# A change to a kernel

A Trainium2 kernel in raw Bass. Each change is traced through the code before it is run; then its result is given, and at the end why.

## The inputs

From the reference program:

~~~python
kernel_name = 'mk_hybrid_d1_jaxref_r8_0e676f'
~~~

The reference program's inputs, by name, type and shape:

~~~text
L0_attn_a_hidden_states: float32 [16, 256, 128]
L0_attn_a_in_proj_w: float32 [4864, 128]
L0_attn_a_in_proj_b: float32 [4864]
L0_attn_a_conv_w: float32 [2304, 4]
L0_attn_a_dt_bias: float32 [32]
L0_attn_a_A_log: float32 [32]
L0_attn_a_L: float32 [32, 15]
L0_attn_a_D: float32 [32]
L0_attn_a_norm_w: float32 [2048]
L0_attn_a_out_proj_w: float32 [128, 2048]
L0_attn_a_out_proj_b: float32 [128]
L0_attn_b_gate_W: float32 [1152, 128]
L0_attn_b_value_W: float32 [128, 128]
L0_attn_b_gamma: float32 [128]
L0_attn_b_beta: float32 [128]
L0_ffn_Wq: float32 [128, 128]
L0_ffn_bq: float32 [128]
L0_ffn_Wk: float32 [128, 128]
L0_ffn_bk: float32 [128]
L0_ffn_Wv: float32 [128, 128]
L0_ffn_bv: float32 [128]
L0_ffn_Wo: float32 [128, 128]
L0_ffn_bo: float32 [128]
L0_ffn_gW: float32 [128, 8]
L0_ffn_gb: float32 [8]
L0_ffn_W1: float32 [8, 128, 256]
L0_ffn_b1: float32 [8, 256]
L0_ffn_W2: float32 [8, 256, 128]
L0_ffn_b2: float32 [8, 128]
L0_ffn_ln1_g: float32 [128]
L0_ffn_ln1_b: float32 [128]
L0_ffn_ln2_g: float32 [128]
L0_ffn_ln2_b: float32 [128]
~~~

## The kernel

This version passes the check below. Parts that the changes do not touch are left out, as marked.

~~~python
import numpy as np
import concourse.bass as bass
from concourse import mybir
from concourse.alu_op_type import AluOpType as ALU
from contextlib import ExitStack
F32 = mybir.dt.float32
BF16 = mybir.dt.bfloat16
ACT = mybir.ActivationFunctionType
AX = mybir.AxisListType
P = 128
BATCH, T, HID = 16, 256, 128
NT = T // P
H, HD, NS, NLV_W, KCONV = 32, 64, 128, 15, 4
DIM = H * HD
NF = DIM // P
CONV = DIM + 2 * NS
NLV = T.bit_length() - 1
QT = 32
NQ = P // QT
NODES = QT - 1
LOW = QT.bit_length() - 1
HG = 8
NSML = H * (1 + NLV + 1)
OFF_MASK, OFF_NODE = 0, QT
NHI = 3
OFF_HIGH, OFF_TOP = 3 * H, 3 * H + 3 * NHI * NT
R_LOW, R_HIGH = QT + 3 * NODES, OFF_TOP + 3
NH, AD, FF, NE = 16, 8, 256, 8
SLOTROWS = 96
ROW_MAX = 9 * AD
SHIFTS = (-32, -16, -4, -1, 1, 4, 16, 32)
NG = len(SHIFTS) + 1
MAXSH = max(SHIFTS)
EPS = 1e-5
NEG = -1e30
UNITS = [(t, hg) for t in range(NT) for hg in range(H // HG)]
NU = len(UNITS)
N2 = NF // 2
PTS = 5
XS = 6
ATTS = 4
def bc(ap, axis, n):
    dims = [list(d) for d in ap.ap]
    dims.insert(axis, [0, n])
    return bass.AP(tensor=ap.tensor, offset=ap.offset, ap=dims)
def dram(ap, offset, dims):
    return bass.AP(tensor=ap.tensor, offset=ap.offset + offset, ap=dims)
def node_row(k, j):
    return sum(QT >> (i + 1) for i in range(k)) + j
def high_row(t, node):
    return OFF_HIGH + 3 * (NHI * t + node)
def shape_constants():
    c = {}
    c["ident"] = np.eye(P, dtype=np.float32)
    c["tri"] = np.triu(np.ones((P, P), np.float32))
    low = np.zeros((P, NQ, P), np.float32)
# ... lines 57 to 76 left out
    before = np.zeros((P, NE, NE), np.float32)
# ... lines 78 to 81 left out
PERIOD = """
# ... lines 83 to 111 left out
START = """
"""
SILU_SET = ("silu", "zact", "mix")
EXP_SET = {"gates": (2, 3, 4), "wexp": range(NU), "exps": range(NH // 4), "tail": (5,), "outp": (1,)}
def hop_words(text):
    for word in text.split():
        name, rest = word.split(".")
        step, n = rest.split("+")
        yield name[:-1], int(name[-1]), int(step), int(n)
def order():
    period = list(hop_words(PERIOD))
    runs = [(what, lay, n, step) for what, lay, step, n in hop_words(START) if n < BATCH]
# ... lines 124 to 128 left out
    for what, lay, n, step in runs:
# ... lines 130 to 135 left out
def banks_of(what, lay, n, k):
    if what == "gates":
        return 0, (0, 1, 2, 0, 1, 0, 0)[k]
    if what == "place":
        return 0, 1
    if what in ("conv", "zgate"):
        return 0, 2
    if what in ("qk", "xt"):
        return 0, 1
    if what == "weigh":
        return 0, 2 * (1 + UNITS[k][0])
    if what == "sum":
        return 0, 1
    if what == "ssq":
        return 0, int(k == 0)
    if what == "outp":
        return 0, int(k == 0)
    if what == "experts":
        return 1, int(k < 2)
    if what in ("up", "down"):
        return 1, 2 if what == "up" else 1
    if what == "mix":
        return 1, (0, 2)[k] if k < 2 else int(k <= NG + 2 - 1) if k < NG + 2 else int(k == NG + 2)
    return 1, {"fn": (0, 1), "q": (1, 1), "v": (1,), "smax": (4,) * 4, "maxt": (1,), "es": (4,) * 4,
               "ep": (1,) * 4, "tail": (2, 1, 1, 0, 1, 1, 0)}.get(what, (0,) * 9)[k]
def build(nc, d, out):
    hops = order()
    bank_at, nth, uses, seen_hops = {}, {}, [0] * 8, {}
    turn = [0, 0]
    for hop in hops:
        ring, n = banks_of(*hop)
        for j in range(n):
            b = 4 * ring + turn[ring] % 4
            bank_at[hop, j] = (b, uses[b])
            turn[ring] += 1
            uses[b] += 1
        key = (hop[0], hop[3])
# ... lines 173 to 175 left out
    with ctx:
        def sb(name, shape, dt=F32):
            return ctx.enter_context(nc.sbuf_tensor(name, shape, dt))
        def sem(name):
            return ctx.enter_context(nc.semaphore(name))
# ... lines 181 to 183 left out
        consts = gates_consts
        def load(name, shape, src, dt=F32):
            t = sb("c_" + name, shape, dt)
            consts.append((t[tuple(slice(None) for _ in shape)], src))
            return t
        def row_bc(ap, n):
            return dram(ap, 0, [[0, P], [1, n]])
# ... lines 191 to 194 left out
        ident = load("ident", [P, P], d["ident"])
        tri = load("tri", [P, P], d["tri"])
        head_ind = load("head_ind", [P, H], d["head_ind"])
        consts = conv_consts
        b_in = load("b_in", [P, 2 * NF + 2], d["in_b_cols"])
        conv_w = load("conv_w", [P, NF + 2, KCONV], d["conv_cols"])
        consts = in_consts
        w_in = load("w_in", [P, DIM + CONV], d["in_wT"])
        d_skip = load("d_skip", [P, H], row_bc(d["D"], H))
        consts = rest_consts
        w_out = load("w_out", [P, NF, HID], d["out_wT"])
        norm_w = load("norm_w", [P, NF], d["norm_cols"])
        b_out = load("b_out", [P, HID], row_bc(d["out_b"], HID))
        before = load("before", [P, NE * NE], d["before"])
        w_q, w_k, w_v, w_o = (load(n, [P, P], d[n]) for n in ("Wq", "Wk", "Wv", "Wo"))
        b_q, b_k = (load(n, [P, 1], d[n]) for n in ("bq", "bk"))
        b_v, b_o, ln1_g, ln1_b, ln2_g, ln2_b, mix_g, mix_b = (
            load(n, [P, HID], row_bc(d[n], HID))
            for n in ("bv", "bo", "ln1_g", "ln1_b", "ln2_g", "ln2_b", "gamma", "beta"))
        w_gate = load("w_gate", [P, NE], d["gW"])
        b_gate = load("b_gate", [P, NE], row_bc(d["gb"], NE))
        w_1 = load("w_1", [P, NE, FF], d["W1"])
        b_1 = load("b_1", [P, NE * FF // P], d["b1_cols"])
        w_2 = load("w_2", [P, NE * FF // P, HID], d["W2"])
        b_2 = load("b_2", [NE, HID], d["b2"])
        w_mix = load("w_mix", [P, NG * HID], d["gate_WT"])
        w_val = load("w_val", [P, HID], d["value_WT"])
        x_b = [sb(f"x_{i}", [P, NT, HID]) for i in range(XS)]
        xn_a = sb("xn_a", [P, NT, HID])
        xnT_a = sb("xnT_a", [P, T])
        SPL = sb("SPL", [P, NT, NSML])
        Z = sb("Z", [P, NF, T])
        at = 3 * NT * NSML + 3 * NT * H
        work = sb("work", [P, at + NT * 3 * NLV * H // 2])
        U, W1t, W2t = (work[:, k * NT * NSML:(k + 1) * NT * NSML].rearrange("p (i c) -> p i c", i=NT) for k in range(3))
        CL = W1t[:, :, 0:NLV * H].rearrange("p i (l h) -> p i l h", h=H)
        at = 3 * NT * NSML
        g_t, gr, ln_dt = (work[:, at + k * NT * H:at + (k + 1) * NT * H].rearrange("p (i h) -> p i h", i=NT)
                          for k in range(3))
        at += 3 * NT * H
        c_parts = work[:, at:at + NT * 3 * NLV * H // 2].bitcast(BF16).rearrange("p (i a c) -> p i a c", i=NT, a=3)
        xs_b = [work[:, (3 + 2 * k) * T:(5 + 2 * k) * T].rearrange("p (k t) -> p k t", k=2) for k in range(3)]
        bc_pair = work[:, 9 * T:11 * T].rearrange("p (k t) -> p k t", k=2)
# ... lines 238 to 245 left out
        X = sb("X", [P, NT, DIM])
# ... lines 247 to 259 left out
        eps_col = sb("eps_col", [P, 1])
        src_b = [sb(f"src{i}", [P, NT, HID]) for i in range(2)]
        srcT_b = [sb(f"srcT{i}", [P, T]) for i in range(2)]
        qkf = sb("qkf", [P, 2, T])
        qparts = sb("qparts", [P, 3, T], BF16)
        q_stack = sb("q_stack", [SLOTROWS, NH, T], BF16)
        k_stack = sb("k_stack", [SLOTROWS, NH, T], BF16)
        V9 = sb("V9", [P, NT, NH, 32])
        nmax = sb("nmax", [P, NT, NH])
        nmax_bf = sb("nmax_bf", [P, NT, NH], BF16)
        maxT = sb("maxT", [NH, T], BF16)
        pt_b = [sb(f"pt{i}", [P, 2, T]) for i in range(PTS)]
        O_sb = sb("O_sb", [P, 4, T])
        rden = sb("rden", [P, NT, NH])
        attnT = sb("attnT", [P, T])
        x1_b = [sb(f"x1_{i}", [P, NT, HID]) for i in range(2)]
        x1T_b = [sb(f"x1T_{i}", [P, T]) for i in range(2)]
        gate_l = sb("gate_l", [P, NT, NE])
        gate_e = sb("gate_e", [P, NT, NE])
        gate_s = sb("gate_s", [P, NT])
        w_e_b = [sb(f"w_e{i}", [P, NT, NE]) for i in range(2)]
        w_eT = sb("w_eT", [NE, T])
        hid_b = [[sb(f"hid{i}_{k}", [P, 2, T]) for k in range(2)] for i in range(2)]
        xs_first, bc_first = [hid_b[0][0], hid_b[0][1], hid_b[1][0]], hid_b[1][1]
        ff_b = [sb(f"ff{i}", [P, NT, HID]) for i in range(2)]
        gate_gq = [[f[:, :, :].rearrange("p i c -> p (i c)")[:, k * NT * NE * NE:(k + 1) * NT * NE * NE].rearrange(
            "p (i a b) -> p i a b", i=NT, a=NE) for k in range(2)] for f in ff_b]
        o_flat = O_sb[:, :, :].rearrange("p g t -> p (g t)")
        v_ext, mix_acc = o_flat[:, 0:T + 2 * MAXSH], o_flat[:, 2 * T:3 * T]
        st_a, mv_a, rs_a = sb("lnst_a", [P, NT, 6]), sb("lnmv_a", [P, NT, 2]), sb("lnrs_a", [P, NT])
        st_b = [sb(f"lnst{i}", [P, NT, 6]) for i in range(4)]
        mv_b = [sb(f"lnmv{i}", [P, NT, 2]) for i in range(4)]
        rs_b = [sb(f"lnrs{i}", [P, NT]) for i in range(4)]
        var_eps = sb("var_eps", [P, NT])
        neg_half = sb("neg_half", [P, NT])
        ps = [ctx.enter_context(nc.psum_tensor(f"ps{'AB'[i // 4]}{i % 4}", [P, 512], F32)) for i in range(8)]
        lvl_scr = nc.dram_tensor("lvl_scr", [3, NLV, T, H], BF16)[:, :, :, :]
        qk_scrd = [nc.dram_tensor(f"qk_scr{i}", [NH, ROW_MAX, T], BF16)[:, :, :] for i in range(2)]
        filled = [sem(f"filled{i}") for i in range(8)]
        drained = [sem(f"drained{i}") for i in range(8)]
# ... lines 300 to 324 left out
        def bank(hop, j=0):
            b, u = bank_at[hop, j]
            return ps[b], b, u
        def full(hop, j=0):
            b, u = bank_at[hop, j]
            return filled[b], u + 1
        def empty(hop, j=0):
            b, u = bank_at[hop, j]
            return drained[b], u + 1
        roots = {}
        for hop in hops:
# ... lines 336 to 338 left out
        for hop in hops:
# ... lines 340 to 342 left out
        for hop in hops:
# ... lines 344 to 348 left out
        def attn_hop(what, k, u):
            return attn_order[what, k][u]
        attn_order = {}
        for hop in hops:
            attn_order.setdefault((hop[0], hop[3]), []).append(hop)
        def tile_index(n, t, hg, s):
            return 17 * n + sum(1 + t_ for t_, _ in UNITS[:UNITS.index((t, hg))]) + s
        def att_free(a):
            n, i = divmod(a, 17)
            if i < 12:
                u = next(k for k in range(NU) if tile_index(0, *UNITS[k], UNITS[k][0]) >= i)
                return full(("sum", 0, n, u))
            if i < 15:
                return sq_done, 3 * n + (i - 12) + 1
            return full(("ssq", 0, n, 0)) if i == 15 else (ms_ready, n + 1)
        def pt_free(a):
            u, i = divmod(a, 16)
            g = i // 4
            return full(attn_hop("ep", g, u))
        class Own:
            def __init__(self, s):
                self.s, self.n = s, 0
            def step(self):
                self.n += 1
                return self.s, 1
            def now(self):
                return self.s, self.n
# ... lines 376 to 393 left out
        NLOADS = len(lvl_loads)
        def conv_tiles(k):
            return [NF, NF + 1] if k == 0 else [2 * k - 2, 2 * k - 1]
        def tap_count(n, c):
            return (NF + 2) * n + (c + 3 if c < NF else c - NF + 1)
        def silu_count(n, f2):
            return (N2 + 1) * n + (f2 + 2)
        def conv_pair(n, f2):
            if n == 0:
                return bc_first if f2 < 0 else xs_first[f2 % 3]
            return bc_pair if f2 < 0 else xs_b[f2 % 3]
# ... lines 405 to 463 left out
        def _(e):
            e.wait_ge(gates_loaded, 16 * len(gates_consts))
            for hop in hops:
                what, lay, n, k = hop
                if what == "gates" and k == 1:
# ... lines 469 to 472 left out
                    e.transpose(t[:, 0:P], xn_a[:, 0, :], ident[:, :])
                    e.transpose(t[:, P:T], xn_a[:, 1, :], ident[:, :]).then_inc(filled[b], 1)
                elif what == "gates" and k == 2:
                    e.wait_ge(*empty(("gates", 0, n, 1)))
# ... lines 477 to 592 left out
                elif what == "outp" and k < NT:
# ... lines 594 to 602 left out
                    if k == 1:
# ... lines 604 to 608 left out
                        e.matmul(ts[:, T + 1:T + 2], ssq[:, P:T], share[:, :], start=True, stop=True,
                                 skip_group_check=True).then_inc(ms_ready, 1)
                elif what == "fn" and k == 1:
                    t, b, u = bank(hop)
# ... lines 613 to 615 left out
                    e.transpose(t[:, 0:P], src_b[lay][:, 0, :], ident[:, :])
                    e.transpose(t[:, P:T], src_b[lay][:, 1, :], ident[:, :]).then_inc(filled[b], 1)
                elif what == "q":
                    t, b, u = bank(hop)
# ... lines 620 to 687 left out
                elif what == "tail" and k == 1:
# ... lines 689 to 692 left out
                    e.transpose(t[:, 0:P], ff_b[lay][:, 0, :], ident[:, :])
                    e.transpose(t[:, P:T], ff_b[lay][:, 1, :], ident[:, :]).then_inc(filled[b], 1)
                elif what == "tail" and k == 2:
                    t, b, u = bank(hop)
# ... lines 697 to 701 left out
                elif what == "tail" and k == 4:
                    t, b, u = bank(hop)
                    e.wait_ge(x1_ready, nth[hop] + 1)
                    if u:
                        e.wait_ge(drained[b], u)
                    e.transpose(t[:, 0:P], x1_b[lay][:, 0, :], ident[:, :])
                    e.transpose(t[:, P:T], x1_b[lay][:, 1, :], ident[:, :]).then_inc(filled[b], 1)
                elif what == "tail" and k == 5:
                    t, b, u = bank(hop)
                    e.wait_ge(*empty(("tail", lay, n, 4)))
                    if u:
                        e.wait_ge(drained[b], u)
                    e.matmul(t[:, 0:NE], x1T_b[lay][:, 0:P], w_gate[:, :], start=True, stop=True)
                    e.matmul(t[:, NE:2 * NE], x1T_b[lay][:, P:T], w_gate[:, :], start=True, stop=True).then_inc(filled[b], 1)
                elif what == "experts" and k == 0:
                    t, b, u = bank(hop)
                    e.wait_ge(we_ready, nth[hop] + 1)
                    if u:
                        e.wait_ge(drained[b], u)
                    e.transpose(t[0:NE, 0:P], w_e_b[lay][:, 0, :], ident[:, :])
                    e.transpose(t[0:NE, P:T], w_e_b[lay][:, 1, :], ident[:, :]).then_inc(filled[b], 1)
                elif what == "experts" and k == 1:
                    t, b, u = bank(hop)
                    e.wait_ge(*empty(("experts", lay, n, 0)))
                    if u:
                        e.wait_ge(drained[b], u)
                    e.matmul(t[:, 0:P], w_eT[:, 0:P], b_2[:, :], start=True, stop=True)
                    e.matmul(t[:, P:T], w_eT[:, P:T], b_2[:, :], start=True, stop=True).then_inc(filled[b], 1)
                elif what == "up":
                    for j in range(2):
                        t, b, u = bank(hop, j)
                        if u:
                            e.wait_ge(drained[b], u)
                        e.matmul(t[:, 0:T], w_1[:, k, j * P:(j + 1) * P], x1T_b[lay][:, :],
                                 start=True, stop=True).then_inc(filled[b], 1)
                elif what == "down":
                    t, b, u = bank(hop)
                    hb = hid_b[lay][k % 2]
                    e.wait_ge(*empty(("up", lay, n, k), 1))
                    if u:
                        e.wait_ge(drained[b], u)
                    for i in range(NT):
                        for j in range(2):
                            m = e.matmul(t[:, i * P:(i + 1) * P], hb[:, j, i * P:(i + 1) * P], w_2[:, 2 * k + j, :],
                                         start=(j == 0), stop=(j == 1))
                    m.then_inc(filled[b], 1)
                elif what == "mix" and k == 1:
# ... lines 749 to 752 left out
                    e.transpose(t[:, 0:P], src_b[1][:, 0, :], ident[:, :])
                    e.transpose(t[:, P:T], src_b[1][:, 1, :], ident[:, :]).then_inc(filled[b], 1)
                    t, b, u = bank(hop, 1)
                    e.wait_ge(*empty(hop, 0))
# ... lines 757 to 765 left out
                elif what == "mix" and k == NG + 2:
# ... lines 767 to 770 left out
                    e.transpose(t[:, 0:P], mix_acc[:, 0:P], ident[:, :])
                    e.transpose(t[:, P:T], mix_acc[:, P:T], ident[:, :]).then_inc(filled[b], 1)
        @block.scalar
        def _(e):
# ... lines 775 to 779 left out
            for hop in hops:
# ... lines 781 to 785 left out
                elif what == "gates" and k == 1:
                    t, b, u = bank(hop)
                    e.wait_ge(filled[b], u + 1)
                    e.activation(xnT_a[:, :], t[:, 0:T], ACT.Copy).then_inc(drained[b], 1)
                elif what == "gates" and k == 2:
                    e.wait_ge(*empty(hop, 0))
# ... lines 792 to 795 left out
                elif what == "gates" and k == 3:
                    e.wait_ge(w_ready, n + 1)
                    e.activation(SPL[:, :, :], W2t[:, :, :], ACT.Ln).then_inc(ln_ready, 1)
                    if n == 0:
                        e.wait_ge(setup_loaded, 32)
                        e.activation(low_sel[:, :, :].rearrange("p q s -> p (q s)"), zf[:, 0:NQ * P], ACT.Copy).then_inc(*own.step())
                        for i in range(3):
                            e.activation(high_sel[i][:, :], zf[:, (NQ + i) * P:(NQ + i + 1) * P], ACT.Copy).then_inc(*own.step())
                        e.activation(ident_bf[:, :], ident[:, :], ACT.Copy).then_inc(act_setup, 1)
                elif what == "gates" and k == 4:
                    e.wait_ge(cl_in, n + 1)
# ... lines 807 to 823 left out
                elif what == "qkc":
                    t, b, u = bank(("qk", 0, n, 0))
                    e.wait_ge(filled[b], u + 1)
                    e.activation(QK_all[:, :], t[:, 0:3 * P + NT], ACT.Copy).then_inc(drained[b], 1)
                elif what == "ocopy":
                    t, b, u = bank(("ep", lay, n, k))
                    e.wait_ge(filled[b], u + 1)
                    e.activation(O_sb[:, k, :], t[:, 0:T], ACT.Copy).then_inc(drained[b], 1)
                elif what == "silu":
                    e.wait_ge(conv_done, silu_count(n, k - 1))
# ... lines 834 to 842 left out
                elif what == "xcopy":
                    t, b, u = bank(("xt", 0, n, k))
                    e.wait_ge(filled[b], u + 1)
                    e.activation(X[:, :, k * 2 * P:(k + 1) * 2 * P], t[:, :].rearrange("p (i c) -> p i c", i=NT),
                                 ACT.Copy).then_inc(drained[b], 1)
                elif what == "wexp":
                    tt, hg = UNITS[k]
# ... lines 850 to 860 left out
                elif what == "ssq":
# ... lines 862 to 867 left out
                    if k == 3:
# ... lines 869 to 871 left out
                        ssq = att_b[(a + 1) % ATTS][:, 0:2, :].rearrange("p a t -> p (a t)")
                        e.activation(ssq, t[:, 0:T], ACT.Copy).then_inc(ssq_ready, 1)
                elif what == "outp" and k == 1:
                    t, b, u = bank(("ssq", 0, n, 0))
# ... lines 876 to 879 left out
                elif what == "fn" and k == 1:
                    t, b, u = bank(hop)
                    e.wait_ge(filled[b], u + 1)
                    e.activation(srcT_b[lay][:, :], t[:, 0:T], ACT.Copy).then_inc(drained[b], 1)
                elif what == "q":
                    t, b, u = bank(hop)
# ... lines 886 to 891 left out
                elif what == "maxt":
# ... lines 893 to 895 left out
                    e.wait_ge(filled[b], u + 1)
                    e.activation(maxT[:, :], t[:, :].bitcast(BF16)[0:NH, 0:T], ACT.Copy).then_inc(drained[b], 1)
                elif what == "exps":
                    for j in range(4):
# ... lines 900 to 902 left out
                            e.wait_ge(*pt_free(a - PTS))
                        e.wait_ge(filled[b], u + 1)
                        e.activation(pt_b[a % PTS][:, :, :].rearrange("p h q -> p (h q)"), t[:, :], ACT.Exp,
                                     scale=float(AD) ** -0.5).then_inc(drained[b], 1)
                elif what == "tail" and k == 1:
                    t, b, u = bank(hop)
                    e.wait_ge(filled[b], u + 1)
                    e.activation(attnT[:, :], t[:, 0:T], ACT.Copy).then_inc(drained[b], 1)
                elif what == "tail" and k == 4:
                    t, b, u = bank(hop)
                    e.wait_ge(filled[b], u + 1)
                    e.activation(x1T_b[lay][:, :], t[:, 0:T], ACT.Copy).then_inc(drained[b], 1)
                elif what == "tail" and k == 5:
                    e.wait_ge(gate_in, nth[hop] + 1)
                    e.activation(gate_e[:, :, :], gate_l[:, :, :], ACT.Exp).then_inc(gate_exp, 1)
                elif what == "experts" and k == 0:
                    t, b, u = bank(hop)
                    e.wait_ge(filled[b], u + 1)
                    e.activation(w_eT[:, :], t[0:NE, 0:T], ACT.Copy).then_inc(drained[b], 1)
                elif what == "relu":
                    if k >= 2:
                        e.wait_ge(*full(("down", lay, n, k - 2)))
                    for j in range(2):
                        t, b, u = bank(("up", lay, n, k), j)
                        e.wait_ge(filled[b], u + 1)
                        e.activation(hid_b[lay][k % 2][:, j, :], t[:, 0:T], ACT.Relu,
                                     bias=b_1[:, 2 * k + j:2 * k + j + 1]).then_inc(drained[b], 1)
                elif what == "mix" and k == 1:
                    t, b, u = bank(hop, 0)
                    e.wait_ge(filled[b], u + 1)
                    e.activation(srcT_b[1][:, :], t[:, 0:T], ACT.Copy).then_inc(drained[b], 1)
                    t, b, u = bank(hop, 1)
                    if n:
                        e.wait_ge(mix_prod, NG * n)
                    e.wait_ge(filled[b], u + 1)
                    e.activation(v_ext[:, MAXSH:MAXSH + T], t[:, 0:T], ACT.Copy, scale=0.5)
                    e.activation(v_ext[:, 0:MAXSH], t[:, T - MAXSH:T], ACT.Copy, scale=0.5)
                    e.activation(v_ext[:, MAXSH + T:], t[:, 0:MAXSH], ACT.Copy, scale=0.5).then_inc(drained[b], 1)
                elif what == "mix" and 2 <= k < NG + 2:
                    t, b, u = bank(hop)
# ... lines 943 to 947 left out
                elif what == "mix" and k == NG + 2:
# ... lines 949 to 951 left out
                    e.wait_ge(filled[b], u + 1)
                    e.activation(ff_b[0][:, :, :].rearrange("p i c -> p (i c)"), t[:, 0:T], ACT.Copy).then_inc(drained[b], 1)
        @block.vector
        def _(e):
            own = Own(dve_step)
            def stats_of(x, st, mv):
                for i in range(NT):
                    e.bn_stats(st[:, i, :], x[:, i, :]).then_inc(*own.step())
                e.wait_ge(*own.now())
                e.bn_aggr(mv[:, 0, :], st[:, 0, :]).then_inc(*own.step())
                return e.bn_aggr(mv[:, 1, :], st[:, 1, :])
            def normalise(y, x, mv, rs):
                for i in range(NT):
                    m = e.scalar_tensor_tensor(out=y[:, i, :], in0=x[:, i, :], scalar=mv[:, i, 0:1], in1=bc(rs[:, i], 1, HID),
                                               op0=ALU.subtract, op1=ALU.mult)
                    if i < NT - 1:
                        m.then_inc(*own.step())
                return m
            def ln_slot(what, lay):
                return (3 if lay else 2) if what == "experts" else 2 if what == "mix" else lay
# ... lines 972 to 975 left out
            e.wait_ge(gates_loaded, 16 * len(gates_consts))
            e.tensor_tensor(b_small[:, 0:H], b_small[:, 0:H], dt_bias[:, :], ALU.add).then_inc(*own.step())
            e.tensor_tensor(b_small[:, H:], b_small[:, H:], lvl_scale[:, :], ALU.mult).then_inc(*own.step())
            e.tensor_tensor(w_small[:, H:], w_small[:, H:], lvl_scale[:, :], ALU.mult).then_inc(*own.step())
# ... lines 980 to 982 left out
            for hop in hops:
# ... lines 984 to 991 left out
                elif what == "gates" and k == 2:
                    for i in range(NT):
# ... lines 994 to 998 left out
                        e.wait_ge(filled[b], u + 1)
                        e.tensor_tensor(U[:, i, :], t[:, 0:NSML], b_small[:, :], ALU.add).then_inc(drained[b], 1)
                    if n == 0:
                        e.wait_ge(conv_loaded, 16 * len(conv_consts))
# ... lines 1003 to 1014 left out
                elif what == "gates" and k == 3:
                    e.wait_ge(e_ready, n + 1)
                    e.scalar_tensor_tensor(out=W2t[:, :, :], in0=W1t[:, :, :], scalar=1.0, in1=W1t[:, :, :],
                                           op0=ALU.add, op1=ALU.max).then_inc(w_ready, 1)
                    e.wait_ge(w_ready, n + 1)
                    e.scalar_tensor_tensor(out=W1t[:, :, :], in0=W2t[:, :, :], scalar=-1.0, in1=W1t[:, :, :],
                                           op0=ALU.add, op1=ALU.subtract).then_inc(*own.step())
                    e.wait_ge(*own.now())
                    e.scalar_tensor_tensor(out=U[:, :, :], in0=U[:, :, :], scalar=0.0, in1=W1t[:, :, :],
                                           op0=ALU.max, op1=ALU.subtract).then_inc(*own.step())
                elif what == "gates" and k == 4:
                    e.wait_ge(ln_ready, n + 1)
                    e.wait_ge(*own.now())
                    e.tensor_tensor(SPL[:, :, :], SPL[:, :, :], U[:, :, :], ALU.add).then_inc(*own.step())
                    e.wait_ge(*own.now())
                    e.tensor_tensor(g_t[:, :, :], SPL[:, :, 0:H], bc(neg_a[:, :], 1, NT), ALU.mult).then_inc(g_ready, 1)
# ... lines 1031 to 1037 left out
                elif what == "gates" and k == 5:
                    e.wait_ge(*empty(("gates", 0, n, 4)))
                    e.wait_ge(cl_out, n + 1)
                    for i in range(NT):
                        e.tensor_tensor(CL[:, i, :, :], CL[:, i, :, :], bc(gc[:, i, :], 1, NLV), ALU.add).then_inc(cl_ready, 1)
                elif what == "gates" and k == 6:
                    e.wait_ge(cl_ready, NT * (n + 1))
# ... lines 1045 to 1063 left out
                elif what == "taps":
# ... lines 1065 to 1083 left out
                    e.wait_ge(*empty(("conv", 0, n, k), 1))
                    e.tensor_tensor(edge, edge, conv_edge[:, conv_tiles(k)[0]:conv_tiles(k)[0] + 2, :], ALU.add).then_inc(conv_done, 1)
                elif what == "coef":
                    if n == 0:
# ... lines 1088 to 1092 left out
                    e.wait_ge(*own.now())
                    e.tensor_tensor(ccoef[:, :, :], ccoef[:, :, :], bc(d_skip[:, :], 1, NT), ALU.add).then_inc(ccoef_ready, 1)
                elif what == "prod":
                    tt, hg = UNITS[k]
# ... lines 1097 to 1111 left out
                elif what == "ssq" and k == 0 and n == 0:
                    e.wait_ge(rest_loaded, 16 * len(rest_consts))
                    for f in range(NF):
                        m = e.tensor_scalar(w_out[:, f, :], w_out[:, f, :], norm_w[:, f:f + 1], None, ALU.mult)
                        m.then_inc(*(own.step() if f < NF - 1 else (dve_setup, 1)))
                elif what == "outp" and k == 2:
                    t, b, u = bank(("outp", 0, n, 0))
                    e.wait_ge(rms_ready, n + 1)
                    e.wait_ge(filled[b], u + 1)
                    e.scalar_tensor_tensor(out=osb[:, 0, :], in0=t[:, 0:P], scalar=rms[:, 0:1], in1=b_out[:, :],
                                           op0=ALU.mult, op1=ALU.add).then_inc(*own.step())
                    e.scalar_tensor_tensor(out=osb[:, 1, :], in0=t[:, P:T], scalar=rms[:, 1:2], in1=b_out[:, :],
                                           op0=ALU.mult, op1=ALU.add).then_inc(drained[b], 1)
                    e.wait_ge(*empty(("outp", 0, n, 0)))
                    e.tensor_tensor(xb[:, :, :], xb[:, :, :], osb[:, :, :], ALU.add).then_inc(*own.step())
                elif what == "fn" and k == 0:
                    if lay:
# ... lines 1129 to 1171 left out
                elif what == "tail" and k == 2:
                    t, b, u = bank(hop)
                    e.wait_ge(src_bo, bo_adds[lay, n])
                    e.wait_ge(filled[b], u + 1)
                    e.tensor_tensor(x1_b[lay][:, :, :], t[:, 0:T].rearrange("p (i c) -> p i c", c=HID), src_b[lay][:, :, :],
                                    ALU.add).then_inc(drained[b], 1)
                elif what == "tail" and k == 3:
                    x1 = x1_b[lay]
                    e.wait_ge(*empty(("tail", lay, n, 2)))
                    stats_of(x1, st_b[lay], mv_b[lay]).then_inc(var_ready, 1)
                elif what == "tail" and k == 4:
                    x1 = x1_b[lay]
                    e.wait_ge(rstd_ready, roots["tail", lay, n, 3])
                    normalise(x1, x1, mv_b[lay], rs_b[lay]).then_inc(x1_normal, 1)
                elif what == "tail" and k == 5:
                    t, b, u = bank(hop)
                    e.wait_ge(filled[b], u + 1)
                    e.tensor_tensor(gate_l[:, :, :], t[:, 0:NT * NE].rearrange("p (i n) -> p i n", n=NE),
                                    bc(b_gate[:, :], 1, NT), ALU.add).then_inc(drained[b], 1)
                    e.wait_ge(*empty(hop))
                    e.tensor_reduce(gate_s[:, :], gate_l[:, :, :], AX.X, ALU.max).then_inc(*own.step())
                    e.wait_ge(*own.now())
                    e.tensor_tensor(gate_l[:, :, :], gate_l[:, :, :], bc(gate_s[:, :], 2, NE), ALU.subtract).then_inc(gate_in, 1)
                elif what == "tail" and k == 6:
                    gate_g, gate_q = gate_gq[lay]
                    w_e = w_e_b[lay]
                    mine, other = bc(gate_l[:, :, :], 3, NE), bc(gate_l[:, :, :], 2, NE)
                    e.wait_ge(gate_in, nth[hop] + 1)
                    e.tensor_tensor(gate_q[:, :, :, :], other, mine, ALU.is_equal).then_inc(sel_cmp, 1)
                    e.tensor_tensor(gate_g[:, :, :, :], other, mine, ALU.is_gt).then_inc(sel_cmp, 1)
                    e.wait_ge(gate_exp, nth[hop] + 1)
                    e.tensor_reduce(gate_s[:, :], gate_e[:, :, :], AX.X, ALU.add).then_inc(*own.step())
                    e.wait_ge(*own.now())
                    e.reciprocal(gate_s[:, :], gate_s[:, :]).then_inc(*own.step())
                    e.wait_ge(*own.now())
                    e.tensor_tensor(gate_e[:, :, :], gate_e[:, :, :], bc(gate_s[:, :], 2, NE), ALU.mult).then_inc(*own.step())
                    e.wait_ge(sel_ready, nth[hop] + 1)
                    e.tensor_reduce(w_e[:, :, :], gate_g[:, :, :, :], AX.X, ALU.add).then_inc(*own.step())
                    e.wait_ge(*own.now())
                    e.scalar_tensor_tensor(out=w_e[:, :, :], in0=w_e[:, :, :], scalar=1.5, in1=gate_e[:, :, :],
                                           op0=ALU.is_lt, op1=ALU.mult).then_inc(we_ready, 1)
                elif what == "experts" and k == 1:
                    t, b, u = bank(hop)
                    e.wait_ge(filled[b], u + 1)
                    e.tensor_tensor(ff_b[lay][:, :, :], t[:, 0:T].rearrange("p (i c) -> p i c", c=HID), x1_b[lay][:, :, :],
                                    ALU.add).then_inc(drained[b], 1)
                elif what == "acc":
                    ff, w_e = ff_b[lay], w_e_b[lay]
                    t, b, u = bank(("down", lay, n, k))
                    e.wait_ge(*(empty(("experts", lay, n, 1)) if k == 0 else empty(("down", lay, n, k - 1))))
                    e.wait_ge(filled[b], u + 1)
                    for i in range(NT):
                        m = e.scalar_tensor_tensor(out=ff[:, i, :], in0=t[:, i * P:(i + 1) * P], scalar=w_e[:, i, k:k + 1],
                                                   in1=ff[:, i, :], op0=ALU.mult, op1=ALU.add)
                    m.then_inc(drained[b], 1)
                elif what == "experts" and k == 2:
                    e.wait_ge(*empty(("down", lay, n, NE - 1)))
                    stats_of(ff_b[lay], st_b[ln_slot(what, lay)], mv_b[ln_slot(what, lay)]).then_inc(var_ready, 1)
                elif what == "experts" and k == 3:
                    ff, s = ff_b[lay], ln_slot(what, lay)
                    e.wait_ge(rstd_ready, roots["experts", lay, n, 2])
                    normalise(ff, ff, mv_b[s], rs_b[s]).then_inc(ff_normal, 1)
                elif what == "mix" and k == 0:
                    e.wait_ge(ff_taken, ends["experts", 0, n, 3])
                    stats_of(xb, st_b[2], mv_b[2]).then_inc(var_ready, 1)
                elif what == "mix" and k == 1:
                    e.wait_ge(rstd_ready, roots["mix", lay, n, 0])
                    normalise(src_b[1], xb, mv_b[2], rs_b[2]).then_inc(mixn_ready, 1)
                elif what == "mix" and 2 <= k < NG + 2:
                    j = k - 2
                    shift = ((0,) + SHIFTS)[j]
                    th, prod = hid_b[0][j % 2][:, 0, :], (mix_acc[:, :] if j == 0 else hid_b[0][j % 2][:, 1, :])
                    if j == 0:
                        e.wait_ge(*empty(("mix", lay, n, 1), 1))
# ... lines 1246 to 1248 left out
                    e.scalar_tensor_tensor(out=prod, in0=th, scalar=1.0, in1=v_ext[:, MAXSH + shift:MAXSH + shift + T],
                                           op0=ALU.add, op1=ALU.mult).then_inc(mix_prod, 1)
                elif what == "mix" and k == NG + 2:
                    e.wait_ge(*empty(hop))
                    stats_of(ff_b[0], st_b[2], mv_b[2]).then_inc(var_ready, 1)
                elif what == "mix" and k == NG + 3:
                    ff = ff_b[0]
# ... lines 1256 to 1258 left out
        def _(e):
            own = Own(pool_step)
            def affine(y, g, b):
                e.tensor_tensor(y[:, :, :], y[:, :, :], bc(g[:, :], 1, NT), ALU.mult).then_inc(*own.step())
                e.wait_ge(*own.now())
                return e.tensor_tensor(y[:, :, :], y[:, :, :], bc(b[:, :], 1, NT), ALU.add)
            e.memset(neg_half[:, :], -0.5).then_inc(*own.step())
            e.wait_ge(*own.now())
            for hop in hops:
                what, lay, n, k = hop
                xb = x_b[n % XS]
                if hop in roots:
                    slot = 2 if what == "mix" else (3 if lay else 2) if what == "experts" else lay
                    mv, rs = (mv_a, rs_a) if what == "gates" else (mv_b[slot], rs_b[slot])
                    e.wait_ge(var_ready, roots[hop])
                    e.tensor_scalar(var_eps[:, :], mv[:, :, 1], EPS, None, ALU.add).then_inc(*own.step())
                    e.wait_ge(*own.now())
                    e.tensor_tensor(rs[:, :], var_eps[:, :], neg_half[:, :], ALU.pow).then_inc(rstd_ready, 1)
# ... lines 1277 to 1282 left out
                elif what == "gates" and k == 5 and n == 0:
                    e.wait_ge(dve_setup, 1)
                    for q in range(NQ):
                        e.tensor_copy(low_buf[0:QT, q * QT:(q + 1) * QT, :], bc(ident[0:QT, 0:QT], 2, H)).then_inc(*own.step())
                elif what == "bcp":
                    e.wait_ge(silu_done, silu_count(n, -1))
                    e.tensor_tensor(bc_prod[:, :], conv_pair(n, -1)[:, 0, :], conv_pair(n, -1)[:, 1, :], ALU.mult).then_inc(bc_product, 1)
                elif what == "gates" and k == 6:
# ... lines 1291 to 1302 left out
                    if n == 0:
                        for q in range(NQ, T // QT):
                            e.tensor_copy(low_buf[0:QT, q * QT:(q + 1) * QT, :], bc(ident[0:QT, 0:QT], 2, H)).then_inc(
                                *(own.step() if q < T // QT - 1 else (pool_setup, 1)))
                        e.memset(q_stack[:, :, :], 0.0).then_inc(*own.step())
# ... lines 1308 to 1314 left out
                elif what == "q":
# ... lines 1316 to 1329 left out
                    if k == 1:
                        e.wait_ge(rest_loaded, 16 * len(rest_consts))
                        e.wait_ge(*full(("fn", lay, n, 1)))
                        e.tensor_tensor(src_b[lay][:, :, :], src_b[lay][:, :, :], bc(b_o[:, :], 1, NT), ALU.add).then_inc(src_bo, 1)
                elif what == "tail" and k == 4:
                    e.wait_ge(x1_normal, nth[hop] + 1)
                    affine(x1_b[lay], ln1_g, ln1_b).then_inc(x1_ready, 1)
                elif what == "tail" and k == 6:
                    gate_g, gate_q = gate_gq[lay]
                    e.wait_ge(sel_cmp, 2 * (nth[hop] + 1))
                    e.tensor_tensor(gate_q[:, :, :, :], gate_q[:, :, :, :],
                                    bc(before[:, :].rearrange("p (a b) -> p a b", b=NE), 1, NT), ALU.mult).then_inc(*own.step())
                    e.wait_ge(*own.now())
                    e.tensor_tensor(gate_g[:, :, :, :], gate_g[:, :, :, :], gate_q[:, :, :, :], ALU.add).then_inc(sel_ready, 1)
                elif what == "experts" and k == 3:
                    ff = ff_b[lay]
                    e.wait_ge(ff_normal, ends[hop])
                    affine(ff, ln2_g, ln2_b).then_inc(*own.step())
                    e.wait_ge(*own.now())
                    e.tensor_tensor(xb[:, :, :], xb[:, :, :], ff[:, :, :], ALU.add).then_inc(ff_taken, 1)
                elif what == "mix" and 3 <= k < NG + 2:
                    j = k - 2
                    e.wait_ge(mix_prod, NG * n + j + 1)
                    if j > 1:
                        e.wait_ge(mix_sum, (NG - 1) * n + j - 1)
                    e.tensor_tensor(mix_acc[:, :], mix_acc[:, :], hid_b[0][j % 2][:, 1, :], ALU.add).then_inc(mix_sum, 1)
                elif what == "mix" and k == NG + 3:
                    ff = ff_b[0]
                    e.wait_ge(ff_normal, ends[hop])
                    affine(ff, mix_g, mix_b).then_inc(*own.step())
                    e.wait_ge(*own.now())
                    e.tensor_tensor(xb[:, :, :], xb[:, :, :], ff[:, :, :], ALU.add).then_inc(ff_taken, 1)
                elif what == "own":
                    tt, hg = UNITS[k]
# ... lines 1364 to 1368 left out
                    if n or k >= 2:
                        e.wait_ge(*full(("sum", 0, n, k - 2) if k >= 2 else ("sum", 0, n - 1, NU - 2 + k)))
                    e.tensor_tensor(own_b[k % 2][:, :].rearrange("p (h c) -> p h c", c=HD),
                                    X[:, tt, h0 * HD:(h0 + HG) * HD].rearrange("p (h c) -> p h c", c=HD),
                                    bc(ccoef[:, tt, h0:h0 + HG], 2, HD), ALU.mult).then_inc(own_done, 1)
def lay_out(i):
    def f(a):
        return np.ascontiguousarray(a)
    a = {k: np.asarray(v) for k, v in i.items()}
    pa, pb, pf = "L0_attn_a_", "L0_attn_b_", "L0_ffn_"
    w, b = a[pa + "in_proj_w"], a[pa + "in_proj_b"]
    n_big = DIM + CONV
    lvl_w = w[n_big + H:].reshape(H, NLV_W, HID).transpose(1, 0, 2)[:NLV + 1].reshape(-1, HID)
    lvl_b = b[n_big + H:].reshape(H, NLV_W).T[:NLV + 1].reshape(-1)
    o = {
        "x": a[pa + "hidden_states"],
        "in_wT": f(w[:n_big].T), "in_b_cols": f(b[:n_big].reshape(-1, P).T),
        "small_wT": f(np.concatenate([w[n_big:n_big + H], lvl_w]).T),
        "small_b": np.concatenate([b[n_big:n_big + H], lvl_b]),
        "dt_bias": a[pa + "dt_bias"], "A_log": a[pa + "A_log"], "D": a[pa + "D"],
        "L_lvl": f(a[pa + "L"].T[:NLV + 1]).reshape(-1),
        "conv_cols": f(a[pa + "conv_w"].reshape(-1, P, KCONV).transpose(1, 0, 2)),
        "norm_cols": f(a[pa + "norm_w"].reshape(-1, P).T),
        "out_wT": f(a[pa + "out_proj_w"].T.reshape(NF, P, HID).transpose(1, 0, 2)), "out_b": a[pa + "out_proj_b"],
        "gate_WT": f(a[pb + "gate_W"].T), "value_WT": f(a[pb + "value_W"].T),
        "gamma": a[pb + "gamma"], "beta": a[pb + "beta"],
        "bq": a[pf + "bq"].reshape(P, 1), "bk": a[pf + "bk"].reshape(P, 1),
        "W1": f(a[pf + "W1"].transpose(1, 0, 2)),
        "b1_cols": f(a[pf + "b1"].reshape(-1, P).T),
        "W2": f(a[pf + "W2"].reshape(-1, P, HID).transpose(1, 0, 2)), "b2": a[pf + "b2"],
    }
    for n in ("Wq", "Wk", "Wv", "Wo", "bv", "bo", "gW", "gb", "ln1_g", "ln1_b", "ln2_g", "ln2_b"):
        o[n] = a[pf + n]
    o.update(shape_constants())
    return o
def kernel(**inputs):
    import concourse.bacc as _bacc
    from concourse.bass_utils import run_bass_kernel_spmd as _run
    nc = _bacc.Bacc("TRN2", target_bir_lowering=False, num_devices=1, dynamic_dma_scratch_size=1024)
    arrays = lay_out(inputs)
    d = {n: nc.dram_tensor("in_" + n, v.shape, mybir.dt.from_np(v.dtype), kind="ExternalInput").ap()
         for n, v in arrays.items()}
    out = nc.dram_tensor("out_0", (BATCH, T, HID), F32, kind="ExternalOutput").ap()
    build(nc, d, out)
    r = _run(nc, [{"in_" + n: v for n, v in arrays.items()}], core_ids=[0])
    return r.results[0]["out_0"]
~~~

## The check

Each version is built for the chip and then run in the instruction-level simulator with its race detector on. The run must end, and the outputs must be finite and agree with the reference within bounds. A version can fail by a data race, a semaphore race, a deadlock, NaN or inf, wrong values, a read of memory that it has not written, or a refusal by the build. The simulator fills memory that was never written with NaN and refuses most reads of bytes that still belong to an earlier tile. The race detector takes semaphore waits and drains, with what follows from them, as order. Queue order serves between TensorE's matmuls and transposes, except in the row-tile case below; on another engine it does not order a compute instruction's write after an earlier compute instruction's read, whatever the distance. It also counts as data races, when nothing orders them, two engines on one PSUM bank and 32-partition quadrant, reads included; two matmuls from different row tiles of one tiling mode into one bank and quadrant; and two Pool instructions in which different Q7 cores both read or both write the same 16 partitions, the cores being counted from each operand's start partition. A wait on an engine's compute instruction covers its earlier compute instructions. Most reads of SBUF or PSUM bytes last written under another tensor's name are refused, padding included.

## Change 1, to the kernel above

~~~diff
--- before.py
+++ after.py
@@ -27,6 +27,8 @@
 R_LOW, R_HIGH = QT + 3 * NODES, OFF_TOP + 3
 NH, AD, FF, NE = 16, 8, 256, 8
 SLOTROWS = 96
+WE_STEP = 32
+WE_ROWS = WE_STEP + NE
 ROW_MAX = 9 * AD
 SHIFTS = (-32, -16, -4, -1, 1, 4, 16, 32)
 NG = len(SHIFTS) + 1
@@ -216,7 +218,7 @@
         w_1 = load("w_1", [P, NE, FF], d["W1"])
         b_1 = load("b_1", [P, NE * FF // P], d["b1_cols"])
         w_2 = load("w_2", [P, NE * FF // P, HID], d["W2"])
-        b_2 = load("b_2", [NE, HID], d["b2"])
+        b_2 = load("b_2", [WE_ROWS, HID], d["b2"])
         w_mix = load("w_mix", [P, NG * HID], d["gate_WT"])
         w_val = load("w_val", [P, HID], d["value_WT"])
         x_b = [sb(f"x_{i}", [P, NT, HID]) for i in range(XS)]
@@ -277,8 +279,8 @@
         gate_l = sb("gate_l", [P, NT, NE])
         gate_e = sb("gate_e", [P, NT, NE])
         gate_s = sb("gate_s", [P, NT])
-        w_e_b = [sb(f"w_e{i}", [P, NT, NE]) for i in range(2)]
-        w_eT = sb("w_eT", [NE, T])
+        w_e_b = [sb(f"w_e{i}", [P, NT, WE_STEP]) for i in range(2)]
+        w_eT = sb("w_eT", [WE_ROWS, P])
         hid_b = [[sb(f"hid{i}_{k}", [P, 2, T]) for k in range(2)] for i in range(2)]
         xs_first, bc_first = [hid_b[0][0], hid_b[0][1], hid_b[1][0]], hid_b[1][1]
         ff_b = [sb(f"ff{i}", [P, NT, HID]) for i in range(2)]
@@ -718,15 +720,18 @@
                     e.wait_ge(we_ready, nth[hop] + 1)
                     if u:
                         e.wait_ge(drained[b], u)
-                    e.transpose(t[0:NE, 0:P], w_e_b[lay][:, 0, :], ident[:, :])
-                    e.transpose(t[0:NE, P:T], w_e_b[lay][:, 1, :], ident[:, :]).then_inc(filled[b], 1)
+                    e.transpose(t[0:WE_ROWS, 0:P], w_e_b[lay][:, :, :].rearrange("p i c -> p (i c)")[:, 0:WE_ROWS],
+                                ident[:, :]).then_inc(filled[b], 1)
                 elif what == "experts" and k == 1:
                     t, b, u = bank(hop)
                     e.wait_ge(*empty(("experts", lay, n, 0)))
                     if u:
                         e.wait_ge(drained[b], u)
-                    e.matmul(t[:, 0:P], w_eT[:, 0:P], b_2[:, :], start=True, stop=True)
-                    e.matmul(t[:, P:T], w_eT[:, P:T], b_2[:, :], start=True, stop=True).then_inc(filled[b], 1)
+                    for i in range(NT):
+                        r = i * WE_STEP
+                        m = e.matmul(t[:, i * P:(i + 1) * P], w_eT[r:r + NE, :], b_2[r:r + NE, :], start=True, stop=True,
+                                     skip_group_check=True)
+                    m.then_inc(filled[b], 1)
                 elif what == "up":
                     for j in range(2):
                         t, b, u = bank(hop, j)
@@ -918,7 +923,7 @@
                 elif what == "experts" and k == 0:
                     t, b, u = bank(hop)
                     e.wait_ge(filled[b], u + 1)
-                    e.activation(w_eT[:, :], t[0:NE, 0:T], ACT.Copy).then_inc(drained[b], 1)
+                    e.activation(w_eT[:, :], t[0:WE_ROWS, 0:P], ACT.Copy).then_inc(drained[b], 1)
                 elif what == "relu":
                     if k >= 2:
                         e.wait_ge(*full(("down", lay, n, k - 2)))
@@ -1194,7 +1199,9 @@
                     e.tensor_tensor(gate_l[:, :, :], gate_l[:, :, :], bc(gate_s[:, :], 2, NE), ALU.subtract).then_inc(gate_in, 1)
                 elif what == "tail" and k == 6:
                     gate_g, gate_q = gate_gq[lay]
-                    w_e = w_e_b[lay]
+                    w_e = w_e_b[lay][:, :, 0:NE]
+                    if n == 0:
+                        e.memset(w_e_b[lay][:, :, NE:WE_STEP], 0.0).then_inc(*own.step())
                     mine, other = bc(gate_l[:, :, :], 3, NE), bc(gate_l[:, :, :], 2, NE)
                     e.wait_ge(gate_in, nth[hop] + 1)
                     e.tensor_tensor(gate_q[:, :, :, :], other, mine, ALU.is_equal).then_inc(sel_cmp, 1)
@@ -1395,7 +1402,8 @@
         "bq": a[pf + "bq"].reshape(P, 1), "bk": a[pf + "bk"].reshape(P, 1),
         "W1": f(a[pf + "W1"].transpose(1, 0, 2)),
         "b1_cols": f(a[pf + "b1"].reshape(-1, P).T),
-        "W2": f(a[pf + "W2"].reshape(-1, P, HID).transpose(1, 0, 2)), "b2": a[pf + "b2"],
+        "W2": f(a[pf + "W2"].reshape(-1, P, HID).transpose(1, 0, 2)),
+        "b2": np.concatenate([a[pf + "b2"], np.zeros((WE_STEP - NE, HID), np.float32), a[pf + "b2"]]),
     }
     for n in ("Wq", "Wk", "Wv", "Wo", "bv", "bo", "gW", "gb", "ln1_g", "ln1_b", "ln2_g", "ln2_b"):
         o[n] = a[pf + n]
~~~

### Trace

1. Hunks in order.
 - Constants: `WE_STEP = 32`, `WE_ROWS = 40`.
 - `b_2` grows from [8, 128] to [40, 128], still in the `rest_consts` load list.
 - `w_e_b` grows from [P, 2, 8] to [P, 2, 32], two buffers. `w_eT` goes from [8, 256] to [40, 128].
 - TensorE, `experts` k=0: two transposes become one, of 40 columns, into `t[0:40, 0:128]`.
 - TensorE, `experts` k=1: two matmuls now take rows r:r+8 with r = 0 and 32, with `skip_group_check=True`. They write `t[:, 0:128]` and `t[:, 128:256]` of one bank, and one increment of `filled[b]` follows.
 - ScalarE, `experts` k=0: the copy is now [40, 128].
 - VectorE, `tail` k=6: `w_e` is the slice 0:8 of each row of 32. A memset of columns 8:32 runs when n is 0.
 - Host: `b2` is concatenated as 8 + 24 + 8 rows.

2. Are the shapes consistent? The host array has 8 + (32 − 8) + 8 = 40 rows of 128, and `load("b_2", [WE_ROWS, HID], d["b2"])` asks for [40, 128]. Rows 0..7 and rows 32..39 both hold b2, with zeros between. The flattened `w_e_b[lay]` has 64 columns per partition. Columns 0..7 are token tile 0, 8..31 padding, 32..39 token tile 1 and 40..63 padding. The slice `[:, 0:WE_ROWS]` takes 0..39, so transposed row 0..7 is tile 0 and row 32..39 is tile 1. This agrees with `r = i * WE_STEP`. The values are right.

3. Does the transpose read unwritten bytes? It reads columns 8..31, which only `e.memset(w_e_b[lay][:, :, NE:WE_STEP], 0.0)` writes. The memset is issued on VectorE at n == 0 for each `lay`, before that hop's final `scalar_tensor_tensor`, which increments `we_ready`. TensorE waits `e.wait_ge(we_ready, nth[hop] + 1)`, and a wait on an engine's compute instruction covers its earlier compute instructions. For later n nothing overwrites the padding: `w_e` is the slice 0:NE, and `acc` only reads `w_e[:, i, k:k+1]` with k below 8. The reads are of written zeros.

4. Is the memset in conflict with a neighbour? It touches bytes that no other VectorE instruction touches, and its increment goes to `own`, whose counter is stepped with it. Later `e.wait_ge(*own.now())` lines simply wait for one more. The two `lay` values use different buffers, so `n == 0` happens once for each. No earlier reader of either buffer exists in the printed lines. Nothing arises here.

5. Is the ScalarE copy legal? It reads `t[0:40, 0:128]` from partition 0, fp32, and writes `w_eT[:, :]`, 40 partitions from 0, after `filled[b], u + 1`. The transposed output covers exactly [40, 128], so all 40 rows are written in PSUM before the read. PE's k=1 waits `empty(("experts", lay, n, 0))`, which this copy's increment of `drained[b]` meets. The write of `w_eT` over the previous hop's matmul reads is ordered through the later transpose's `filled` increment, TensorE completing its matmuls in program order. That closes this one, apart from the row-tile question taken next.

6. Operands of the k=1 matmuls. For i = 0: lhsT `w_eT[0:8, :]` is [8, 128], rhs `b_2[0:8, :]` is [8, 128], output `t[:, 0:128]`, 128 partitions. For i = 1: lhsT `w_eT[32:40, :]`, rhs `b_2[32:40, :]`, output `t[:, 128:256]`. Both operands start at partition 32, an allowed row start, and they agree. So the instruction itself is legal.

7. Which row tiles do these take? The Trainium skill's TensorE page says that the row position follows from where `lhsT` and `rhs` start in SBUF, in strips of 32. With K = 8 each matmul fits one 32-row strip: the first is in row tile 0, the second in row tile 32. Both have 128 columns and K = 8, so they share a tiling mode. In the earlier version both matmuls took `w_eT[:, 0:P]` and `w_eT[:, P:T]` from partition 0, so both were in row tile 0 and queue order served.

8. Do they share a bank and a quadrant? `t, b, u = bank(hop)` is taken once, before the loop, so both outputs are in `ps[b]`, one [128, 512] fp32 bank. Columns 0..127 and 128..255 are disjoint, but the partitions are 0..127 in both, all four quadrants. The skill's PSUM page states that different row tiles cannot access the same PSUM bank at the same time, that software must keep them apart, and that two TensorE writes from different row tiles of one mode into one bank and quadrant raise the collision; disjoint columns do not help, since the conflict is counted per bank and quadrant.

9. Does anything order the two? Between the i = 0 and i = 1 matmuls the loop body has no `wait_ge` and no `then_inc`; the only increment is `m.then_inc(filled[b], 1)` after the loop. There is no drain. The check says that queue order serves between TensorE's matmuls and transposes except between matmuls from different row tiles of one tiling mode into one PSUM bank and quadrant. So the pair is unordered, at the first `experts` k=1 hop and at every later one. `skip_group_check=True` concerns accumulation groups, not this.

10. Remaining places. Each matmul has `start=True` and a disjoint column range. The second clears written-bits over the bank but not the data, and nothing accumulates afterwards, so the values would survive. VectorE's read of `t[:, 0:T]` waits on `filled[b], u + 1`. SBUF growth is small: 2 × 192 bytes for `w_e_b`, less 512 for `w_eT`, and `b_2` keeps its 512 bytes per partition. A space refusal is not at issue.

11. Weighing. The shapes, the padding, the copy and the host layout hold. The one fault is the pair of k=1 matmuls in row tiles 0 and 32 writing one bank across all quadrants with no semaphore between them. It lies in the printed code and does not depend on schedule or on left-out lines. A refusal by the builder is not indicated by any printed line. The forecast is a data race on PSUM at the first `experts` k=1 hop.

Verdict before the run: it fails with a data race (chance of passing: 4 in 100).

### Result

The version failed with a data race.

~~~text
PsumBankConflict: PSUM bank conflict (core 0): PE WRITE(psB0) and the earlier PE WRITE(psB0) both use PSUM bank 4, partitions 0-31, and nothing orders them: the earlier instruction is PE instruction #768 and engine PE is only synchronized with PE instructions through #767. PSUM collision: two Tensor Engine matmuls from different row tiles (stationary operands at SBUF partitions 0 and 32, tiling mode 32x128) write the same PSUM bank quadrant (partitions 0-127 and 0-127) without ordering. The PE array runs different row tiles of one tiling mode concurrently; on trn2 this is NRT error 1004 (PSUM_COLLISION) at 4 or more fp32 columns per matmul and silently wrong sums at 1-2 columns.
Prior Instruction I-2599 :  PE Matmult wait:S[drained4]>=13 out=[dt.float32@psB0_set:[[512, 128], [1, 128]]] in=[dt.float32@c_b_2_set:[[128, 8], [1, 128]], dt.float32@w_eT_set:[[128, 8], [1, 128]]] start_tensor_calc=True stop_tensor_calc=True tile_size=(32, 128) tile_position=(0, 0) 
Current Instruction I-2600 :  PE Matmult out=[dt.float32@psB0_set+128:[[512, 128], [1, 128]]] in=[dt.float32@c_b_2_set+4096:[[128, 8], [1, 128]], dt.float32@w_eT_set+4096:[[128, 8], [1, 128]]] start_tensor_calc=True stop_tensor_calc=True tile_size=(32, 128) tile_position=(32, 0)  update:S[filled4]++1
~~~

## Trying a fix

Steps 7 to 9 found it: I-2599 and I-2600 are the `experts` k=1 matmuls, stationary partitions 0 and 32, both writing `psB0`, bank 4. The repair must supply a completion wait between them; queue order through #767 does not cover #768.

~~~diff
--- before.py
+++ after.py
@@ -300,4 +300,5 @@
         filled = [sem(f"filled{i}") for i in range(8)]
         drained = [sem(f"drained{i}") for i in range(8)]
+        we_tile = sem("we_tile")
         act_step, dve_step, pool_step = sem("act_step"), sem("dve_step"), sem("pool_step")
         act_setup, dve_setup, pool_setup = sem("act_setup"), sem("dve_setup"), sem("pool_setup")
@@ -732,4 +733,7 @@
                         m = e.matmul(t[:, i * P:(i + 1) * P], w_eT[r:r + NE, :], b_2[r:r + NE, :], start=True, stop=True,
                                      skip_group_check=True)
+                        if i == 0:
+                            m.then_inc(we_tile, 1)
+                            e.wait_ge(we_tile, nth[hop] + 1)
                     m.then_inc(filled[b], 1)
                 elif what == "up":
~~~

The first matmul raises `we_tile` on completion, and TensorE waits for it before the second, so the two row tiles no longer overlap. `filled[b]` keeps its single increment. The count assumes that `nth[hop]` numbers the `experts` k=1 hops from 0, likely by the printed `key`. One more semaphore should fit. A second fault hidden behind the first is possible, but the padding, copy and values traced correctly. Chance of passing: 92 in 100.

The patched version passed the check.

The pass confirms that a completion wait between the two matmuls cures the fault in the simulator; the patched version was not run on a chip. It gives up the overlap of the two row tiles. A wait is not the only repair, as the "must" of the try has it: a PSUM bank for each row tile would also keep the writes apart. The try's "queue order through #767" misreads the message: #767 is how far PE is synchronized, and queue order does not serve here. The count `nth[hop] + 1` rested on left-out lines, as the forecast said; the run bears it out.

## Why change 1 failed

Queue order does not serve between matmuls from different row tiles of one tiling mode into one PSUM bank and quadrant, and disjoint columns do not help: the check, the message and the skill's PSUM page give this rule. In the passing original, `w_eT[:, 0:P]` and `w_eT[:, P:T]` both start at partition 0, so the row tile is the same. A chip would be harmed: error 1004 comes at 4 or more fp32 columns, and here there are 128.

The trace in hindsight. Steps 7 to 9 decided it and hold. By step 10's own figures SBUF use does not grow but falls by 128 bytes per partition (384 more, 512 less). Step 10's "the values would survive" holds for the written-bits, and the patched version, where both matmuls still start a group in one bank, passes; the unordered collision itself is an error on a chip. The failing run stopped at the race, but the patched version keeps the padding, the memset and the [40, 128] copy and passes, which settles the doubts of steps 2 to 5 in the simulator.

To carry over. When a change puts the operands of matmuls in different row tiles, check that matmuls from different row tiles of one tiling mode do not write the same PSUM bank and quadrant without a semaphore wait or a drain that orders them, even at disjoint columns.
